# Denominator path of the chunked linear attention: the query-times-cumulative-key product moved from Pool to Vector, and the denominator matmuls, drain and reciprocals moved into the value/Hadamard loop

A Trainium2 kernel in raw Bass, reviewed for correctness before it was run.

## The reference

~~~python
import numpy as np
import jax
import jax.numpy as jnp
def _softmax(x, axis=-1):
    return jax.nn.softmax(x, axis=axis)
def _gelu(x):
    return jax.nn.gelu(x, approximate=True)
def _silu(x):
    return jax.nn.silu(x)
def _sigmoid(x):
    return jax.nn.sigmoid(x)
def _layernorm(x, axis=-1, eps=1e-05):
    m = jnp.mean(x, axis=axis, keepdims=True)
    v = jnp.var(x, axis=axis, keepdims=True)
    return (x - m) / jnp.sqrt(v + eps)
def _scatter_add(tgt, idx, src, axis=0):
    return tgt.at[idx].add(src)
def _segment_sum(src, seg, n):
    return jax.ops.segment_sum(src, seg, n)
kernel_name = 'mk_prb_d1_jaxref_r2_124443'
def setup_inputs(seed: int=0):
    np.random.seed(seed)
    _w = jnp.asarray
    def _L0_attn_setup():
        import jax, jax.numpy as jnp
        import numpy as np
        NUM_HEADS = 16
        EPS = 1e-06
        CHUNK = 128
        key = jax.random.key(seed)
        ks = jax.random.split(key, 6)
        B, T, E = (4, 1024, 512)
        s = 0.02
        x = jax.random.normal(ks[0], (B, T, E), jnp.float32)
        Wq = jax.random.normal(ks[1], (E, E), jnp.float32) * s
        Wk = jax.random.normal(ks[2], (E, E), jnp.float32) * s
        Wv = jax.random.normal(ks[3], (E, E), jnp.float32) * s
        Wp = jax.random.normal(ks[4], (E, E), jnp.float32) * s
        bp = jnp.zeros((E,), jnp.float32)
        return {'x': x, 'Wq': Wq, 'Wk': Wk, 'Wv': Wv, 'Wp': Wp, 'bp': bp}
    _L0_attn_in = _L0_attn_setup()
    def _L0_ffn_setup():
        import jax, jax.numpy as jnp
        import numpy as np
        IN_FEATURES = 512
        ACT_BITS = 4
        def _hadamard(size: int) -> np.ndarray:
            h = np.array([[1.0]], dtype=np.float64)
            while h.shape[0] < size:
                h = np.block([[h, h], [h, -h]])
            return (h / np.sqrt(size)).astype(np.float32)
        def _quantize_activations(x, bits=ACT_BITS):
            pos = 2 ** (bits - 1) - 1
            neg = 2 ** (bits - 1)
            scale = jnp.clip(jnp.max(jnp.abs(jax.lax.stop_gradient(x)), axis=-1, keepdims=True), 1e-05) / pos
            q = jnp.clip(jnp.round(x / scale), -neg, pos) * scale
            return x + jax.lax.stop_gradient(q - x)
        def _ternary_quantize_ste(w):
            scale = jnp.clip(jnp.mean(jnp.abs(jax.lax.stop_gradient(w)), axis=1, keepdims=True), 1e-05)
            n = w / scale
            tern = jnp.where(n > 0.5, 1.0, jnp.where(n < -0.5, -1.0, 0.0))
            q = tern * scale
            return w + jax.lax.stop_gradient(q - w)
        key = jax.random.key(seed)
        k1, k2 = jax.random.split(key)
        x = jax.random.normal(k1, (8, 4096, IN_FEATURES), dtype=jnp.float32)
        bound = 1.0 / np.sqrt(IN_FEATURES)
        weight = jax.random.uniform(k2, (512, IN_FEATURES), dtype=jnp.float32, minval=-bound, maxval=bound)
        return {'x': x, 'weight': weight}
    _L0_ffn_in = _L0_ffn_setup()
    _d = {'L0_attn_x': _L0_attn_in['x'], 'L0_attn_Wq': _L0_attn_in['Wq'], 'L0_attn_Wk': _L0_attn_in['Wk'], 'L0_attn_Wv': _L0_attn_in['Wv'], 'L0_attn_Wp': _L0_attn_in['Wp'], 'L0_attn_bp': _L0_attn_in['bp'], 'L0_ffn_weight': _L0_ffn_in['weight']}
    _x0 = _d['L0_attn_x']
    _d['L0_attn_x'] = jax.random.normal(jax.random.fold_in(jax.random.key(seed), 1), (8, 2048, 512), dtype=_x0.dtype)
    del _x0
    return _d
def reference(L0_attn_x, L0_attn_Wq, L0_attn_Wk, L0_attn_Wv, L0_attn_Wp, L0_attn_bp, L0_ffn_weight):
    def _L0_attn_ref(x, Wq, Wk, Wv, Wp, bp):
        import jax, jax.numpy as jnp
        import numpy as np
        NUM_HEADS = 16
        EPS = 1e-06
        CHUNK = 128
        B, T, E = x.shape
        H = NUM_HEADS
        D = E // H
        N = T // CHUNK
        q = x @ Wq.T
        k = x @ Wk.T
        v = x @ Wv.T
        def split_heads(t):
            return t.reshape(B, T, H, D).transpose(0, 2, 1, 3).reshape(B, H, N, CHUNK, D)
        phi_q = jax.nn.elu(split_heads(q)) + 1.0
        phi_k = jax.nn.elu(split_heads(k)) + 1.0
        vh = split_heads(v)
        kv = jnp.einsum('bhncd,bhnce->bhnde', phi_k, vh)
        zk = phi_k.sum(axis=3)
        S_prev = jnp.concatenate([jnp.zeros_like(kv[:, :, :1]), jnp.cumsum(kv, axis=2)[:, :, :-1]], axis=2)
        Z_prev = jnp.concatenate([jnp.zeros_like(zk[:, :, :1]), jnp.cumsum(zk, axis=2)[:, :, :-1]], axis=2)
        A = jnp.einsum('bhncd,bhnsd->bhncs', phi_q, phi_k)
        mask = jnp.tril(jnp.ones((CHUNK, CHUNK), bool))
        A = jnp.where(mask, A, 0.0)
        num = jnp.einsum('bhncs,bhnse->bhnce', A, vh) + jnp.einsum('bhncd,bhnde->bhnce', phi_q, S_prev)
        den = A.sum(-1) + jnp.einsum('bhncd,bhnd->bhnc', phi_q, Z_prev) + EPS
        y = num / den[..., None]
        y = y.reshape(B, H, T, D).transpose(0, 2, 1, 3).reshape(B, T, E)
        return y @ Wp.T + bp
    def _L0_ffn_ref(x, weight):
        import jax, jax.numpy as jnp
        import numpy as np
        IN_FEATURES = 512
        ACT_BITS = 4
        def _hadamard(size: int) -> np.ndarray:
            h = np.array([[1.0]], dtype=np.float64)
            while h.shape[0] < size:
                h = np.block([[h, h], [h, -h]])
            return (h / np.sqrt(size)).astype(np.float32)
        def _quantize_activations(x, bits=ACT_BITS):
            pos = 2 ** (bits - 1) - 1
            neg = 2 ** (bits - 1)
            scale = jnp.clip(jnp.max(jnp.abs(jax.lax.stop_gradient(x)), axis=-1, keepdims=True), 1e-05) / pos
            q = jnp.clip(jnp.round(x / scale), -neg, pos) * scale
            return x + jax.lax.stop_gradient(q - x)
        def _ternary_quantize_ste(w):
            scale = jnp.clip(jnp.mean(jnp.abs(jax.lax.stop_gradient(w)), axis=1, keepdims=True), 1e-05)
            n = w / scale
            tern = jnp.where(n > 0.5, 1.0, jnp.where(n < -0.5, -1.0, 0.0))
            q = tern * scale
            return w + jax.lax.stop_gradient(q - w)
        H = jnp.asarray(_hadamard(IN_FEATURES))
        xh = x @ H
        xq = _quantize_activations(xh)
        wq = _ternary_quantize_ste(weight)
        return jnp.einsum('bsi,oi->bso', xq, wq)
    x = L0_attn_x
    xn = _layernorm(x, axis=-1)
    x = x + _L0_attn_ref(xn, L0_attn_Wq, L0_attn_Wk, L0_attn_Wv, L0_attn_Wp, L0_attn_bp) + _L0_ffn_ref(xn, L0_ffn_weight)
    return x
_drawn_inputs = setup_inputs
def setup_inputs(seed=0):
    import zlib
    import numpy as np
    out = dict(_drawn_inputs(seed))
    spreads = {'L0_attn_bp': (0.0, 0.1)}
    factors = {'L0_attn_Wq': 8.0, 'L0_attn_Wk': 8.0, 'L0_attn_Wv': 4.774, 'L0_attn_Wp': 4.756}
    for name, (base, spread) in spreads.items():
        noise = np.random.default_rng([zlib.crc32(name.encode()), seed]).standard_normal(out[name].shape)
        drawn = base * np.exp(spread * noise) if base else spread * noise
        out[name] = jnp.asarray(drawn.astype(out[name].dtype))
    for name, factor in factors.items():
        out[name] = (out[name] * factor).astype(out[name].dtype)
    return out
~~~

## The kernel before

This version passed the check below.

Parts that the change does not touch are left out, as marked.

~~~python
from contextlib import ExitStack
import concourse.bass as bass
from concourse import mybir
ALU = mybir.AluOpType
ACT = mybir.ActivationFunctionType
AXIS = mybir.AxisListType
ISA_MAX = bass.bass_isa.ReduceOp.max
F32 = mybir.dt.float32
F16 = mybir.dt.float16
U32 = mybir.dt.uint32
P = 128
E = 512
HEAD_DIM = 32
KC = E // P
HPB = P // HEAD_DIM
CHUNK = 128
STACK = 3 * HEAD_DIM
STACK_DMAS = 3 * HPB
TILES = 4
GROUP = TILES * CHUNK
LN_EPS = 1e-5
DEN_EPS = 1e-6
Q_MAX = 7.0
ABS_MIN = 1e-5
X_SCALE = 1024.0
W_SCALE = 256.0
V_SCALE = 2.0 ** -13
ROUND_LOW = 1536.0
ROUND = 1.5 * 2.0 ** 23 + 0x6600
HAD = float(1.0 / E ** 0.5)
def layer_kernel(nc, x, w_q, w_k, w_v, w_p, b_p, w_ffn, had128, out):
# ... lines 32 to 36 left out
    with ExitStack() as ctx:
        def sb(name, shape, dt):
            return ctx.enter_context(nc.sbuf_tensor(name, shape, dt))
        def sem(name):
            return ctx.enter_context(nc.semaphore(name))
# ... lines 42 to 78 left out
        xt_lo = sb("xt_lo", [P, KC, GROUP], F16)
        phi_e = sb("phi_e", [P, 2, GROUP], F32)
        phi_z = sb("phi_z", [P, 2, GROUP], F32)
        phi_q = sb("phi_q", [P, KC, GROUP], F32)
        phi_k = sb("phi_k", [P, KC, GROUP], F32)
        q_parts16 = xn[:, :, :].bitcast(F16).rearrange("p t (s e) -> p (t s) e", s=2)
        q_hi, q_lo = q_parts16[:, 0:KC, :], q_parts16[:, KC:2 * KC, :]
        k_hi, k_lo = sb("k_hi", [P, KC, GROUP], F16), sb("k_lo", [P, KC, GROUP], F16)
        q_stack = sb("q_stack", [P, KC, HPB, GROUP], F16)
        k_stack = sb("k_stack", [P, KC, HPB, GROUP], F16)
        v_tok = sb("v_tok", [P, TILES, E], F32)
        k_tok = sb("k_tok", [P, 2, E], F32)
        a_sb = sb("a_sb", [P, KC, HPB * CHUNK], F32)
        s_sum = sb("s_sum", [P, E], F32)
        s_diag = sb("s_diag", [P, 2, E], F32)
        z_cum = sb("z_cum", [P, KC, GROUP], F32)
        z_carry = sb("z_carry", [P, KC], F32)
        z_last = sb("z_last", [P, KC], F32)
        qz = z_cum
        DEN_REP = HEAD_DIM // HPB
        den = sb("den", [P, GROUP], F32)
        den_rows = nc.dram_tensor("den_rows", (KC * HPB, GROUP), F32, kind="Internal").ap()
        den_inv = z_cum
        y_sb = sb("y_sb", [P, 1, E], F32)
        y_hi = sb("y_hi", [P, 2, E], F16)
# ... lines 104 to 118 left out
        u_low16 = u_round[:, :, :].bitcast(F16).rearrange("p t (e two) -> p t e two", two=2)[:, :, :, 0]
        tern_neg = z_cum[:, :, :]
        ws_diag = phi_e[:, 0, :].rearrange("p (c n) -> p c n", c=KC)
        def bank(name):
            return ctx.enter_context(nc.psum_tensor(name, [P, E], F32))
        ps_t = [bank("ps_t0"), bank("ps_t1")]
        ps_t1_f16 = ps_t[1][:].bitcast(F16)[:, 0:E]
        ps_p = [bank("ps_p0"), bank("ps_p1")]
        ps_y = [bank("ps_y0"), bank("ps_y1")]
        ps_kv, ps_o = bank("ps_kv"), bank("ps_o")
        w_loaded = [sem(f"w_loaded{i}") for i in range(5)]
# ... lines 130 to 156 left out
        u_ready = sem("u_ready")
        zc_ready = sem("zc_ready")
        z_ready = sem("z_ready")
        qz_ready = sem("qz_ready")
        kt_full = sem("kt_full")
        ktok_ready = sem("ktok_ready")
        kv_full = sem("kv_full")
        s_ready = sem("s_ready")
        sdiag_ready = sem("sdiag_ready")
        den_full = sem("den_full")
        den_ready = sem("den_ready")
        inv_ready = sem("inv_ready")
        inv_stored = sem("inv_stored")
        inv_loaded = sem("inv_loaded")
        a_ready = sem("a_ready")
# ... lines 172 to 194 left out
        def cols(j):
            return slice(j * CHUNK, (j + 1) * CHUNK)
        block = ctx.enter_context(nc.Block())
        @block.sync
        def _(sp):
# ... lines 200 to 208 left out
            def step(i, first, last):
# ... lines 210 to 222 left out
                wait(sp, inv_loaded, 16 * HPB * i)
                sp.wait_ge(inv_ready, 2 * (i + 1))
                sp.dma_start(den_rows, den[0:P:DEN_REP, :]).then_inc(inv_stored, 16)
                sp.wait_ge(inv_stored, 16 * (i + 1))
                for h in range(HPB):
                    sp.dma_start(den_inv[h * HEAD_DIM:(h + 1) * HEAD_DIM, :, :],
                                 den_rows[h:KC * HPB:HPB, :].unsqueeze(0).broadcast_to([HEAD_DIM, KC, GROUP])
                                 ).then_inc(inv_loaded, 16)
                if not last:
# ... lines 232 to 239 left out
        def _(pool):
# ... lines 241 to 246 left out
            for h in range(HPB):
                rows = slice(h * HEAD_DIM, (h + 1) * HEAD_DIM)
                pool.wait_ge(const_pool, 5 + h)
                pool.memset(head_block[rows, rows], 1.0).then_inc(const_pool, 1)
# ... lines 251 to 259 left out
            def layer_norm_rstd(i):
# ... lines 261 to 263 left out
                pool.wait_ge(ln_rstd, 2 * i + 1)
                pool.tensor_tensor(shift[:], mean_neg[:], rstd[:], ALU.mult).then_inc(ln_rstd, 1)
            def residual(i):
                pool.wait_ge(x_loaded, 16 * (i + 1))
                for t in range(TILES):
                    pool.tensor_tensor(xb[:, t, :], x_in[:, t, :], bp_row[:], ALU.add).then_inc(xb_ready, 1)
            def add_residual(i, t):
                pool.wait_ge(both_ready, TILES * i + t + 1)
                pool.tensor_tensor(xb[:, t, :], both[:, 0, :], xb[:, t, :], ALU.add).then_inc(o_ready, 1)
            layer_norm_rstd(0)
            pool.wait_ge(bp_loaded, 16)
            pool.wait_ge(wsr_done, 1)
            def step(i, first, last):
                for phi, hi, lo, hi_ready, lo_ready in ((phi_q, q_hi, q_lo, qhi_ready, qlo_ready),
                                                        (phi_k, k_hi, k_lo, khi_ready, klo_ready)):
                    if phi is phi_k:
                        wait(pool, k_stacked, STACK_DMAS * 16 * i)
                    for m in range(KC):
                        pool.wait_ge(hi_ready, KC * i + m + 1)
                        pool.tensor_tensor(lo[:, m, :], phi[:, m, :], hi[:, m, :], ALU.subtract).then_inc(lo_ready, 1)
                        if phi is phi_q and m == 3 and not first:
                            add_residual(i - 1, TILES - 1)
                pool.wait_ge(zc_ready, 2 * (i + 1))
                for m in range(KC):
                    pool.tensor_tensor(qz[:, m, :], z_cum[:, m, :], phi_q[:, m, :], ALU.mult).then_inc(qz_ready, 1)
                if not first:
                    pool.wait_ge(o_stored, 16 * i)
                residual(i)
                def y_low(j):
                    pool.wait_ge(yhi_ready, TILES * i + j + 1)
                    wait(pool, wp_full, TILES * i + j - 1)
                    pool.tensor_tensor(y_lo[:, j % 2, :], y_sb[:, 0, :], y_hi[:, j % 2, :],
                                       ALU.subtract).then_inc(ylo_ready, 1)
                for j in range(TILES):
                    pool.wait_ge(s_ready, 5 * i + j + 1)
                    wait(pool, y_full, TILES * i + j - 1)
                    pool.tensor_tensor(
                        s_diag[:, j % 2, :].rearrange("p (c n) -> p c n", c=KC),
                        s_sum[:, :].rearrange("p (c n) -> p c n", c=KC),
                        head_block[:, :].unsqueeze(1).broadcast_to([P, KC, P]), ALU.mult).then_inc(sdiag_ready, 1)
                    if j:
                        y_low(j - 1)
                    if j == 2 and not last:
                        layer_norm_rstd(i + 1)
                    pool.wait_ge(ffn_drained, TILES * i + j + 1)
                    pool.tensor_tensor(ffn[:, j % 2, :], ffn[:, j % 2, :], ws_row[:], ALU.mult).then_inc(ffn_ready, 1)
                    if j > 1:
                        add_residual(i, j - 2)
# ... lines 312 to 316 left out
        def _(act):
            act.wait_ge(signs_loaded, 16)
            for a in range(2):
                for b in range(2):
                    sign = -1.0 if a & b else 1.0
                    act.activation(had[:, a, b * P:(b + 1) * P], signs[:, 0, :], ACT.Copy, scale=sign).then_inc(had_done, 1)
            act.wait_ge(w_scales, 12)
# ... lines 324 to 332 left out
            act.wait_ge(wsr_full, 1)
            act.activation(ws_row[:], ps_y[1][:], ACT.Copy).then_inc(wsr_done, 1)
            def high_part(i, t):
                act.wait_ge(xt_full, TILES * i + t + 1)
# ... lines 337 to 339 left out
            def layer_norm_apply(i, t):
                if t == 0:
                    act.wait_ge(ln_rstd, 2 * (i + 1))
                    wait(act, q_stacked, STACK_DMAS * 16 * i)
                act.activation(xn[:, t, :], x_in[:, t, :], ACT.Identity, scale=rstd[:, t:t + 1],
                               bias=shift[:, t:t + 1]).then_inc(xn_ready, 1)
            for t in range(TILES):
                layer_norm_apply(0, t)
            for t in range(TILES):
                high_part(0, t)
            def step(i, first, last):
                def phi_high(w, m):
                    ready, hi, hi_ready = ((q_ready, q_hi, qhi_ready), (k_ready, k_hi, khi_ready))[w]
                    phi = (phi_q, phi_k)[w]
                    if w == 1 and m == 0:
                        wait(act, k_stacked, STACK_DMAS * 16 * i)
                    act.wait_ge(ready, KC * i + m + 1)
                    act.activation(hi[:, m, :], phi[:, m, :], ACT.Copy).then_inc(hi_ready, 1)
                for w, (full, parts, ready) in enumerate(((q_full, q_parts, q_ready), (k_full, k_parts, k_ready))):
                    for m in range(KC):
# ... lines 360 to 362 left out
                        elif w == 1 or m >= 2:
                            act.wait_ge(ready, KC * i + m - 1)
                        else:
                            wait(act, k_ready, KC * i + m - 1)
                        act.activation(phi_e[:, m % 2, :], ps_p[m % 2][:], ACT.Relu,
                                       scale=g_neg[:, w:w + 1]).then_inc(parts, 1)
                        act.activation(phi_z[:, m % 2, :], ps_p[m % 2][:], ACT.Identity,
                                       scale=g_qk[:, w:w + 1], bias=phi_scale[:, w:w + 1]).then_inc(parts, 1)
                        act.wait_ge(parts, 3 * (KC * i + m) + 1)
                        act.activation(phi_e[:, m % 2, :], phi_e[:, m % 2, :], ACT.Exp,
                                       scale=-1.0).then_inc(parts, 1)
                        if w == 1 and m == 0:
                            phi_high(0, KC - 1)
                        elif m:
                            phi_high(w, m - 1)
                def keys_by_token(j):
                    act.wait_ge(kt_full, TILES * i + j + 1)
                    wait(act, kv_full, TILES * i + j - 1)
                    act.activation(k_tok[:, j % 2, :], ps_t[0][:], ACT.Copy).then_inc(ktok_ready, 1)
                wait(act, y_full, TILES * i)
                for t in range(TILES):
                    act.wait_ge(v_full, TILES * i + t + 1)
                    act.activation(v_tok[:, t, :], ps_p[0][:], ACT.Copy, scale=V_SCALE).then_inc(v_ready, 1)
                    if t == 0:
                        phi_high(1, KC - 1)
                    if t == TILES - 1:
                        keys_by_token(0)
                    act.wait_ge(u_full, TILES * i + t + 1)
                    wait(act, u_sums, 2 * (TILES * i + t))
                    act.activation(u_half[:], ps_p[1][:, E // 2:], ACT.Copy).then_inc(u_half_ready, 1)
                def y_high(j):
                    act.wait_ge(y_ready, TILES * i + j + 1)
                    wait(act, wp_full, TILES * i + j - 1)
                    act.activation(y_hi[:, j % 2, :], y_sb[:, 0, :], ACT.Copy).then_inc(yhi_ready, 1)
                for j in range(TILES):
                    if j:
                        keys_by_token(j)
                    else:
                        act.wait_ge(den_full, i + 1)
                        wait(act, inv_stored, 16 * i)
                        act.activation(den[:], ps_y[1][:], ACT.Identity, bias=eps_scaled[:, 0:1]).then_inc(den_ready, 1)
                    if j == TILES - 1 and not last:
                        for t in range(TILES - 1):
                            layer_norm_apply(i + 1, t)
                    act.wait_ge(qt_full, TILES * i + j + 1)
                    wait(act, ffn_full, TILES * i + j - 1)
                    act.activation(qt[:, j % 2, :], ps_t1_f16, ACT.Copy, bias=-ROUND_LOW).then_inc(qt_ready, 1)
                    if j == TILES - 1 and not last:
                        high_part(i + 1, 0)
                        layer_norm_apply(i + 1, TILES - 1)
                        high_part(i + 1, 1)
                    if j:
                        y_high(j - 1)
                    act.wait_ge(ffn_full, TILES * i + j + 1)
                    act.wait_ge(u_small, 5 * (TILES * i + j + 1))
                    wait(act, both_ready, TILES * i + j - 1)
                    act.activation(ffn[:, j % 2, :], ps_o[:], ACT.Copy,
                                   scale=tok_scale[:, j:j + 1]).then_inc(ffn_drained, 1)
                if not last:
# ... lines 422 to 426 left out
        def _(dve):
# ... lines 428 to 434 left out
            dve.wait_ge(tern_done, 1)
            dve.tensor_scalar(f_scale[:], f_abs[:], 1.0 / E, ABS_MIN, ALU.mult, ALU.max).then_inc(tern_done, 1)
            dve.wait_ge(tern_done, 2)
            dve.tensor_scalar(f_half[:, 0, :], f_scale[:], 0.5, None, ALU.mult).then_inc(tern_done, 1)
            dve.tensor_scalar(f_half[:, 1, :], f_scale[:], -0.5, None, ALU.mult).then_inc(tern_done, 1)
            dve.wait_ge(tern_done, 4)
            for c in range(KC):
# ... lines 442 to 448 left out
            for c in range(KC):
                dve.tensor_scalar(ws_diag[:, c, :], ident[:], f_scale[:, c:c + 1], None, ALU.mult).then_inc(wsd_done, 1)
            dve.wait_ge(w_max_done, 1)
            dve.tensor_scalar(w_abs[:], w_pow[:], 2.0 ** -100, None, ALU.max).then_inc(w_scales, 1)
# ... lines 453 to 455 left out
            dve.wait_ge(w_scales, 2)
            dve.reciprocal(w_abs[:], w_pow[:]).then_inc(w_scales, 1)
            dve.wait_ge(w_scales, 3)
            dve.tensor_scalar(w_inv[:], w_abs[:], W_SCALE, None, ALU.mult).then_inc(w_scales, 1)
            dve.tensor_scalar(phi_scale[:], w_pow[:, 0:2], 2.0 ** -10, None, ALU.max).then_inc(w_scales, 1)
            dve.tensor_scalar(g_neg[:], w_pow[:, 0:2], -1.0 / (W_SCALE * X_SCALE), None, ALU.mult).then_inc(w_scales, 1)
            dve.tensor_scalar(g_out[:], w_pow[:, 2:3], 1.0 / (W_SCALE * X_SCALE * V_SCALE * W_SCALE), None,
                              ALU.mult).then_inc(w_scales, 1)
            dve.wait_ge(w_scales, 7)
            dve.tensor_tensor(g_out[:], g_out[:], w_pow[:, 3:4], ALU.mult).then_inc(w_scales, 1)
            dve.reciprocal(g_qk[:], phi_scale[:]).then_inc(w_scales, 1)
            dve.wait_ge(w_scales, 9)
            dve.tensor_scalar(phi_scale[:], g_qk[:], 16.0, None, ALU.mult).then_inc(w_scales, 1)
            dve.wait_ge(w_scales, 10)
            dve.scalar_tensor_tensor(out=g_qk[:], in0=w_pow[:, 0:2], scalar=1.0 / (W_SCALE * X_SCALE),
                                     in1=phi_scale[:], op0=ALU.mult, op1=ALU.mult).then_inc(w_scales, 1)
            dve.scalar_tensor_tensor(out=eps_scaled[:], in0=phi_scale[:, 0:1], scalar=DEN_EPS,
                                     in1=phi_scale[:, 1:2], op0=ALU.mult, op1=ALU.mult).then_inc(w_scales, 1)
            dve.wait_ge(w_scales, 12)
            n = 0
            for w, (hi, lo) in enumerate(((wq_hi, wq_lo), (wk_hi, wk_lo), (wv_hi, wv_lo), (wp_hi, wp_lo))):
                for k in range(KC):
                    dve.wait_ge(wt_hi, n + 1)
                    dve.scalar_tensor_tensor(out=lo[:, k, :], in0=ps_p[n % 2][:], scalar=w_inv[:, w:w + 1],
                                             in1=hi[:, k, :], op0=ALU.mult, op1=ALU.subtract).then_inc(wt_lo, 1)
                    n += 1
            def layer_norm_stats(i, t):
# ... lines 483 to 485 left out
            def layer_norm_variance(i):
# ... lines 487 to 490 left out
                dve.tensor_scalar(var_eps[:], mv[:, :, 1], LN_EPS, None, ALU.add).then_inc(ln_stats, 1)
                dve.tensor_scalar(mean_neg[:], mv[:, :, 0], -1.0, None, ALU.mult).then_inc(ln_stats, 1)
            def add_projections(i, t):
                dve.wait_ge(wp_full, TILES * i + t + 1)
                dve.wait_ge(ffn_ready, TILES * i + t + 1)
                wait(dve, o_ready, TILES * i + t)
                dve.scalar_tensor_tensor(out=both[:, 0, :], in0=ps_o[:], scalar=g_out[:, 0:1],
                                         in1=ffn[:, t % 2, :], op0=ALU.mult, op1=ALU.add).then_inc(both_ready, 1)
            def low_part(i, t):
                dve.wait_ge(xhi_ready, TILES * i + t + 1)
                dve.scalar_tensor_tensor(out=xt_lo[:, :, cols(t)], in0=ps_t[t % 2][:].rearrange("p (c n) -> p c n", c=KC),
                                         scalar=X_SCALE, in1=xt_hi[:, :, cols(t)],
                                         op0=ALU.mult, op1=ALU.subtract).then_inc(xlo_ready, 1)
            for t in range(TILES):
                layer_norm_stats(0, t)
            dve.wait_ge(ln_stats, TILES)
            dve.memset(z_carry[:], 0.0).then_inc(const_dve, 1)
            layer_norm_variance(0)
            for t in range(TILES):
                low_part(0, t)
            def step(i, first, last):
                wait(dve, s_ready, 5 * i)
                dve.tensor_scalar(s_sum[:], s_sum[:], carry_on[:, bass.ds(i, 1)], None, ALU.mult).then_inc(s_ready, 1)
                source = z_carry if first else z_last
                dve.tensor_scalar(z_carry[:], source[:], carry_on[:, bass.ds(i, 1)], None, ALU.mult).then_inc(zc_ready, 1)
                wait(dve, y_full, TILES * i)
                wait(dve, qz_ready, KC * i)
                for w, (phi, parts, ready) in enumerate(((phi_q, q_parts, q_ready), (phi_k, k_parts, k_ready))):
                    for m in range(KC):
                        dve.wait_ge(parts, 3 * (KC * i + m + 1))
                        dve.scalar_tensor_tensor(out=phi[:, m, :], in0=phi_e[:, m % 2, :], scalar=phi_scale[:, w:w + 1],
                                                 in1=phi_z[:, m % 2, :], op0=ALU.mult, op1=ALU.max).then_inc(ready, 1)
                        if w == 1:
                            if m == 0:
                                dve.wait_ge(zc_ready, 2 * i + 1)
                                wait(dve, y_ready, TILES * i)
                            dve.wait_ge(k_ready, KC * i + m + 1)
                            dve.tensor_tensor_scan(z_cum[:, m, :], phi_k[:, m, :], phi_k[:, m, :], z_carry[:, m:m + 1],
                                                   ALU.add, ALU.bypass).then_inc(z_ready, 1)
                        if w == 0 and m == 3 and not first:
                            add_projections(i - 1, TILES - 1)
                dve.wait_ge(z_ready, KC * (i + 1))
                dve.tensor_copy(z_last[:], z_cum[:, :, GROUP - 1]).then_inc(zc_ready, 1)
                def butterfly(t):
                    dve.wait_ge(u_half_ready, TILES * i + t + 1)
                    dve.tensor_tensor(u_round[:, t, 0:E // 2], ps_p[1][:, 0:E // 2], u_half[:], ALU.add).then_inc(u_sums, 1)
                    dve.tensor_tensor(u_round[:, t, E // 2:], ps_p[1][:, 0:E // 2], u_half[:],
                                      ALU.subtract).then_inc(u_sums, 1)
                def quantise(t):
                    at = TILES * i + t
                    dve.wait_ge(u_sums, 2 * (at + 1))
                    dve.tensor_reduce(u_abs[:, t:t + 1], u_round[:, t, :], AXIS.X, ALU.max,
                                      apply_absolute_value=True).then_inc(u_small, 1)
                    dve.wait_ge(u_small, 5 * at + 1)
                    dve.tensor_scalar(u_max[:, t:t + 1], u_abs[:, t:t + 1], HAD / X_SCALE, ABS_MIN,
                                      ALU.mult, ALU.max).then_inc(u_small, 1)
                    dve.wait_ge(u_small, 5 * at + 2)
                    dve.reciprocal(u_inv[:, t:t + 1], u_max[:, t:t + 1]).then_inc(u_small, 1)
                    dve.wait_ge(u_small, 5 * at + 3)
                    dve.tensor_scalar(u_mul[:, t:t + 1], u_inv[:, t:t + 1], Q_MAX * HAD / X_SCALE, None,
                                      ALU.mult).then_inc(u_small, 1)
                    dve.tensor_scalar(tok_scale[:, t:t + 1], u_max[:, t:t + 1], 1.0 / Q_MAX, None,
                                      ALU.mult).then_inc(u_small, 1)
                    dve.wait_ge(u_small, 5 * at + 5)
                    dve.tensor_scalar(u_round[:, t, :], u_round[:, t, :], u_mul[:, t:t + 1], ROUND,
                                      ALU.mult, ALU.add).then_inc(u_ready, 1)
                wait(dve, qt_full, TILES * i)
                for t in range(TILES):
                    butterfly(t)
                    if t < TILES - 1:
                        quantise(t)
                def mask_scores(j, m):
                    dve.wait_ge(a_full, KC * (TILES * i + j) + m + 1)
                    if m == 0:
                        wait(dve, y_full, TILES * i + j)
                    dve.tensor_tensor(a_sb[:, m, :].rearrange("p (h n) -> p h n", h=HPB),
                                      ps_p[m % 2][:].rearrange("p (h n) -> p h n", h=HPB),
                                      causal[:, :].unsqueeze(1).broadcast_to([P, HPB, CHUNK]),
                                      ALU.mult).then_inc(a_ready, 1)
                def reciprocals(half):
                    if half == 0:
                        dve.wait_ge(den_ready, i + 1)
                    at = slice(half * (GROUP // 2), (half + 1) * (GROUP // 2))
                    dve.reciprocal(den[:, at], den[:, at]).then_inc(inv_ready, 1)
                def divide(j):
                    dve.wait_ge(y_full, TILES * i + j + 1)
                    if j == 0:
                        dve.wait_ge(inv_loaded, 16 * HPB * (i + 1))
                    wait(dve, ylo_ready, TILES * i + j)
                    dve.tensor_tensor(y_sb[:, 0, :].rearrange("p (c n) -> p c n", c=KC),
                                      ps_y[j % 2][:].rearrange("p (c n) -> p c n", c=KC),
                                      den_inv[:, :, cols(j)], ALU.mult).then_inc(y_ready, 1)
                mask_scores(0, 0)
                mask_scores(0, 1)
                for j in range(TILES):
                    mask_scores(j, 2)
                    mask_scores(j, 3)
                    if j == TILES - 1 and not last:
                        low_part(i + 1, 0)
                        low_part(i + 1, 1)
                    if j == 0:
                        reciprocals(0)
                    dve.wait_ge(kv_full, TILES * i + j + 1)
                    dve.wait_ge(sdiag_ready, TILES * i + j + 1)
                    dve.wait_ge(s_ready, 5 * i + j + 1)
                    if j == 2 and not last:
                        dve.wait_ge(ln_stats, 10 * (i + 1) + TILES)
                    dve.tensor_tensor(s_sum[:], ps_kv[:], s_sum[:], ALU.add).then_inc(s_ready, 1)
                    if j == 2 and not last:
                        layer_norm_variance(i + 1)
                    if j == 0:
                        reciprocals(1)
                    if j:
                        divide(j - 1)
                    if j == 1:
                        quantise(TILES - 1)
                    if j < TILES - 1:
                        mask_scores(j + 1, 0)
                        mask_scores(j + 1, 1)
                    if j == 1 and not last:
                        for t in range(TILES):
                            layer_norm_stats(i + 1, t)
                    if j in (1, 2):
                        add_projections(i, j - 1)
                    if j == TILES - 1:
                        if not last:
                            low_part(i + 1, 2)
                            low_part(i + 1, 3)
                        divide(j)
                        add_projections(i, j - 1)
# ... lines 621 to 623 left out
        def _(pe):
# ... lines 625 to 640 left out
            pe.wait_ge(wsd_done, KC)
            pe.matmul(ps_y[1][:], ones[:], phi_e[:, 0, :], start=True, stop=True).then_inc(wsr_full, 1)
            def transpose_x(i, t):
                pe.wait_ge(xn_ready, TILES * i + t + 1)
                if t >= 2:
                    pe.wait_ge(xlo_ready, TILES * i + t - 1)
                elif isinstance(i, int) and i == 0:
                    pe.wait_ge(ternt_done, KC)
                else:
                    pe.wait_ge(ktok_ready if t == 0 else qt_ready, TILES * i)
                for k in range(KC):
                    last_t = pe.transpose(ps_t[t % 2][:, cols(k)], xn[:, t, k * P:(k + 1) * P], ident[:])
# ... lines 653 to 663 left out
            def project_out(i, t):
                pe.wait_ge(yhi_ready, TILES * i + t + 1)
                pe.wait_ge(ylo_ready, TILES * i + t + 1)
                if t < TILES - 1:
                    pe.wait_ge(ffn_drained, TILES * i + t + 2)
                else:
                    pe.wait_ge(both_ready, TILES * i + t)
                split_product(ps_o[:], [
                    (y[:, t % 2, m * P:(m + 1) * P], wt[:, m, :]) for m in range(KC)
                    for y, wt in ((y_hi, wp_hi), (y_hi, wp_lo), (y_lo, wp_hi))]).then_inc(wp_full, 1)
            def step(i, first, last):
                pe.wait_ge(xlo_ready, TILES * (i + 1))
                for (hi, lo), full, w in (((wq_hi, wq_lo), q_full, 0), ((wk_hi, wk_lo), k_full, 1)):
                    for m in range(KC):
                        if w == 0 and m < 2:
                            wait(pe, a_ready, TILES * KC * i)
                        elif w == 1 and m < 2:
                            pe.wait_ge(q_parts, 3 * (KC * i + m + 2) + 2)
                        else:
                            pe.wait_ge(q_parts if w == 0 else k_parts, 3 * (KC * i + m - 2) + 2)
                        mc = slice(m * P, (m + 1) * P)
                        split_product(ps_p[m % 2][:], [
                            (wt[:, k, mc], xt[:, k, :]) for k in range(KC)
                            for wt, xt in ((hi, xt_hi), (hi, xt_lo), (lo, xt_hi))]).then_inc(full, 1)
                        if w == 0 and m == 2 and not first:
                            project_out(i - 1, TILES - 1)
                def denominators():
                    pe.wait_ge(qz_ready, KC * (i + 1))
                    wait(pe, y_ready, TILES * i)
                    for m in range(KC):
                        mm = pe.matmul(ps_y[1][m * HEAD_DIM:(m + 1) * HEAD_DIM, :], head_block[:, 0:P:HPB],
                                       qz[:, m, :], start=True, stop=True, skip_group_check=True)
                    mm.then_inc(den_full, 1)
                def transpose_k(j):
                    if j == 0:
                        pe.wait_ge(k_ready, KC * (i + 1))
                        pe.wait_ge(xlo_ready, TILES * (i + 1))
                    else:
                        pe.wait_ge(ktok_ready, TILES * i + j)
                    for m in range(KC):
                        last_t = pe.transpose(ps_t[0][:, m * P:(m + 1) * P], phi_k[:, m, cols(j)], ident[:])
                    last_t.then_inc(kt_full, 1)
                for t in range(TILES):
                    if t == 0:
                        pe.wait_ge(k_parts, 3 * (KC * i + 2) + 2)
                    else:
                        pe.wait_ge(v_ready, TILES * i + t)
                    split_product(ps_p[0][:], [
                        (xt[:, k, cols(t)], wt[:, k, :]) for k in range(KC)
                        for xt, wt in ((xt_hi, wv_hi), (xt_hi, wv_lo), (xt_lo, wv_hi))]).then_inc(v_full, 1)
                    if t == 0:
                        pe.wait_ge(k_parts, 3 * (KC * i + 3) + 2)
                    else:
                        pe.wait_ge(u_sums, 2 * (TILES * i + t))
                    if t == TILES - 1:
                        transpose_k(0)
                    for half in range(2):
                        mm = split_product(ps_p[1][:, half * (E // 2):(half + 1) * (E // 2)], [
                            (xt[:, 2 * half + k, cols(t)], had[:, k, :]) for k in range(2)
                            for xt in (xt_hi, xt_lo)])
                    mm.then_inc(u_full, 1)
                def scores(j, m):
                    if j == 0 and m == 0:
                        pe.wait_ge(v_ready, TILES * (i + 1))
                    elif j == 0 and m == 1:
                        pe.wait_ge(u_sums, 2 * TILES * (i + 1))
                    else:
                        pe.wait_ge(a_ready, KC * (TILES * i + j) + m - 1)
                    for h in range(HPB):
                        mm = pe.matmul(ps_p[m % 2][:, h * CHUNK:(h + 1) * CHUNK], k_stack[0:STACK, m, h, cols(j)],
                                       q_stack[0:STACK, m, h, cols(j)], start=True, stop=True)
                    mm.then_inc(a_full, 1)
                pe.wait_ge(q_stacked, STACK_DMAS * 16 * (i + 1))
                pe.wait_ge(k_stacked, STACK_DMAS * 16 * (i + 1))
                scores(0, 0)
                denominators()
                for j in range(TILES):
                    pe.wait_ge(ktok_ready, TILES * i + j + 1)
                    pe.wait_ge(s_ready, 5 * i + j + 1)
                    for m in range(KC):
                        mc = slice(m * P, (m + 1) * P)
                        mm = pe.matmul(ps_kv[:, mc], k_tok[:, j % 2, mc], v_tok[:, j, mc], start=True, stop=True)
                    mm.then_inc(kv_full, 1)
                    if j == 0:
                        scores(0, 1)
                    pe.wait_ge(u_ready, TILES * i + j + 1)
                    if j:
                        pe.wait_ge(qt_ready, TILES * i + j)
                    for k in range(KC):
                        last_t = pe.transpose(ps_t1_f16[:, cols(k)], u_low16[:, j, k * P:(k + 1) * P], ident16[:])
                    last_t.then_inc(qt_full, 1)
                    scores(j, 2)
                    if j == TILES - 1 and not last:
                        transpose_x(i + 1, 0)
# ... lines 758 to 763 left out
                    elif j == 1:
                        pe.wait_ge(ffn_drained, TILES * i + 1)
                    else:
                        pe.wait_ge(both_ready, TILES * i + j - 1)
                    for k in range(KC):
# ... lines 769 to 772 left out
                    if j == 1:
                        pe.wait_ge(den_ready, i + 1)
                    wait(pe, y_ready, TILES * i + j - 1)
                    for m in range(KC):
                        mc = slice(m * P, (m + 1) * P)
                        pe.matmul(ps_y[j % 2][:, mc], s_diag[:, j % 2, mc], phi_q[:, m, cols(j)],
                                  start=(m == 0), stop=False, skip_group_check=True)
                    for m in range(KC):
                        pe.wait_ge(a_ready, KC * (TILES * i + j) + m + 1)
                        for h in range(HPB):
                            rows = slice(h * HEAD_DIM, (h + 1) * HEAD_DIM)
                            mm = pe.matmul(ps_y[j % 2][rows, m * P:(m + 1) * P],
                                           v_tok[:, j, m * P + h * HEAD_DIM:m * P + (h + 1) * HEAD_DIM],
                                           a_sb[:, m, h * CHUNK:(h + 1) * CHUNK],
# ... lines 787 to 799 left out
_INS = ["L0_attn_x", "L0_attn_Wq", "L0_attn_Wk", "L0_attn_Wv", "L0_attn_Wp", "L0_attn_bp", "L0_ffn_weight"]
def kernel(**inputs):
# ... lines 802 to 807 left out
    for name in _INS:
        a = _np.ascontiguousarray(inputs[name])
        arrays[f"in_{name}_dram"] = a
        args.append(nc.dram_tensor(f"in_{name}_dram", a.shape, _mybir.dt.from_np(a.dtype), kind="ExternalInput").ap())
    had128 = _np.array([[-1.0 if bin(a & b).count("1") % 2 else 1.0 for b in range(128)] for a in range(128)],
                       dtype=_np.float32)
    arrays["in_had128_dram"] = had128
    args.append(nc.dram_tensor("in_had128_dram", had128.shape, _mybir.dt.float32, kind="ExternalInput").ap())
    shape = inputs["L0_attn_x"].shape
    args.append(nc.dram_tensor("out_0_dram", shape, _mybir.dt.float32, kind="ExternalOutput").ap())
# ... lines 818 to 821 left out
~~~

## The change

The change takes the product of `z_cum` and `phi_q` off the Pool engine and does it on Vector right after each scan, saving the last scan column to `z_last` first. With `qz` ready earlier, the denominator matmuls, their Scalar drain and the two reciprocal halves move into the `t` loop that projects values and computes the Hadamard transform. The DRAM round trip that spreads the reciprocals over heads then starts well before the first `divide`. `zc_ready` now counts five per step instead of two.

~~~diff
--- before.py
+++ after.py
@@ -282,11 +282,8 @@
                         pool.wait_ge(hi_ready, KC * i + m + 1)
                         pool.tensor_tensor(lo[:, m, :], phi[:, m, :], hi[:, m, :], ALU.subtract).then_inc(lo_ready, 1)
                         if phi is phi_q and m == 3 and not first:
                             add_residual(i - 1, TILES - 1)
-                pool.wait_ge(zc_ready, 2 * (i + 1))
-                for m in range(KC):
-                    pool.tensor_tensor(qz[:, m, :], z_cum[:, m, :], phi_q[:, m, :], ALU.mult).then_inc(qz_ready, 1)
                 if not first:
                     pool.wait_ge(o_stored, 16 * i)
                 residual(i)
                 def y_low(j):
@@ -389,19 +386,19 @@
                         keys_by_token(0)
                     act.wait_ge(u_full, TILES * i + t + 1)
                     wait(act, u_sums, 2 * (TILES * i + t))
                     act.activation(u_half[:], ps_p[1][:, E // 2:], ACT.Copy).then_inc(u_half_ready, 1)
+                    if t == 1:
+                        act.wait_ge(den_full, i + 1)
+                        wait(act, inv_stored, 16 * i)
+                        act.activation(den[:], ps_y[1][:], ACT.Identity, bias=eps_scaled[:, 0:1]).then_inc(den_ready, 1)
                 def y_high(j):
                     act.wait_ge(y_ready, TILES * i + j + 1)
                     wait(act, wp_full, TILES * i + j - 1)
                     act.activation(y_hi[:, j % 2, :], y_sb[:, 0, :], ACT.Copy).then_inc(yhi_ready, 1)
                 for j in range(TILES):
                     if j:
                         keys_by_token(j)
-                    else:
-                        act.wait_ge(den_full, i + 1)
-                        wait(act, inv_stored, 16 * i)
-                        act.activation(den[:], ps_y[1][:], ACT.Identity, bias=eps_scaled[:, 0:1]).then_inc(den_ready, 1)
                     if j == TILES - 1 and not last:
                         for t in range(TILES - 1):
                             layer_norm_apply(i + 1, t)
                     act.wait_ge(qt_full, TILES * i + j + 1)
@@ -513,25 +510,25 @@
                 dve.tensor_scalar(s_sum[:], s_sum[:], carry_on[:, bass.ds(i, 1)], None, ALU.mult).then_inc(s_ready, 1)
                 source = z_carry if first else z_last
                 dve.tensor_scalar(z_carry[:], source[:], carry_on[:, bass.ds(i, 1)], None, ALU.mult).then_inc(zc_ready, 1)
                 wait(dve, y_full, TILES * i)
-                wait(dve, qz_ready, KC * i)
                 for w, (phi, parts, ready) in enumerate(((phi_q, q_parts, q_ready), (phi_k, k_parts, k_ready))):
                     for m in range(KC):
                         dve.wait_ge(parts, 3 * (KC * i + m + 1))
                         dve.scalar_tensor_tensor(out=phi[:, m, :], in0=phi_e[:, m % 2, :], scalar=phi_scale[:, w:w + 1],
                                                  in1=phi_z[:, m % 2, :], op0=ALU.mult, op1=ALU.max).then_inc(ready, 1)
                         if w == 1:
                             if m == 0:
-                                dve.wait_ge(zc_ready, 2 * i + 1)
+                                dve.wait_ge(zc_ready, 5 * i + 1)
                                 wait(dve, y_ready, TILES * i)
                             dve.wait_ge(k_ready, KC * i + m + 1)
                             dve.tensor_tensor_scan(z_cum[:, m, :], phi_k[:, m, :], phi_k[:, m, :], z_carry[:, m:m + 1],
                                                    ALU.add, ALU.bypass).then_inc(z_ready, 1)
+                            dve.wait_ge(z_ready, KC * i + m + 1)
+                            dve.tensor_copy(z_last[:, m:m + 1], z_cum[:, m, GROUP - 1:]).then_inc(zc_ready, 1)
+                            dve.tensor_tensor(qz[:, m, :], z_cum[:, m, :], phi_q[:, m, :], ALU.mult).then_inc(qz_ready, 1)
                         if w == 0 and m == 3 and not first:
                             add_projections(i - 1, TILES - 1)
-                dve.wait_ge(z_ready, KC * (i + 1))
-                dve.tensor_copy(z_last[:], z_cum[:, :, GROUP - 1]).then_inc(zc_ready, 1)
                 def butterfly(t):
                     dve.wait_ge(u_half_ready, TILES * i + t + 1)
                     dve.tensor_tensor(u_round[:, t, 0:E // 2], ps_p[1][:, 0:E // 2], u_half[:], ALU.add).then_inc(u_sums, 1)
                     dve.tensor_tensor(u_round[:, t, E // 2:], ps_p[1][:, 0:E // 2], u_half[:],
@@ -553,26 +550,28 @@
                                       ALU.mult).then_inc(u_small, 1)
                     dve.wait_ge(u_small, 5 * at + 5)
                     dve.tensor_scalar(u_round[:, t, :], u_round[:, t, :], u_mul[:, t:t + 1], ROUND,
                                       ALU.mult, ALU.add).then_inc(u_ready, 1)
+                def reciprocals(half):
+                    if half == 0:
+                        dve.wait_ge(den_ready, i + 1)
+                    at = slice(half * (GROUP // 2), (half + 1) * (GROUP // 2))
+                    dve.reciprocal(den[:, at], den[:, at]).then_inc(inv_ready, 1)
                 wait(dve, qt_full, TILES * i)
                 for t in range(TILES):
                     butterfly(t)
                     if t < TILES - 1:
                         quantise(t)
+                    if t in (1, 2):
+                        reciprocals(t - 1)
                 def mask_scores(j, m):
                     dve.wait_ge(a_full, KC * (TILES * i + j) + m + 1)
                     if m == 0:
                         wait(dve, y_full, TILES * i + j)
                     dve.tensor_tensor(a_sb[:, m, :].rearrange("p (h n) -> p h n", h=HPB),
                                       ps_p[m % 2][:].rearrange("p (h n) -> p h n", h=HPB),
                                       causal[:, :].unsqueeze(1).broadcast_to([P, HPB, CHUNK]),
                                       ALU.mult).then_inc(a_ready, 1)
-                def reciprocals(half):
-                    if half == 0:
-                        dve.wait_ge(den_ready, i + 1)
-                    at = slice(half * (GROUP // 2), (half + 1) * (GROUP // 2))
-                    dve.reciprocal(den[:, at], den[:, at]).then_inc(inv_ready, 1)
                 def divide(j):
                     dve.wait_ge(y_full, TILES * i + j + 1)
                     if j == 0:
                         dve.wait_ge(inv_loaded, 16 * HPB * (i + 1))
@@ -587,20 +586,16 @@
                     mask_scores(j, 3)
                     if j == TILES - 1 and not last:
                         low_part(i + 1, 0)
                         low_part(i + 1, 1)
-                    if j == 0:
-                        reciprocals(0)
                     dve.wait_ge(kv_full, TILES * i + j + 1)
                     dve.wait_ge(sdiag_ready, TILES * i + j + 1)
                     dve.wait_ge(s_ready, 5 * i + j + 1)
                     if j == 2 and not last:
                         dve.wait_ge(ln_stats, 10 * (i + 1) + TILES)
                     dve.tensor_tensor(s_sum[:], ps_kv[:], s_sum[:], ALU.add).then_inc(s_ready, 1)
                     if j == 2 and not last:
                         layer_norm_variance(i + 1)
-                    if j == 0:
-                        reciprocals(1)
                     if j:
                         divide(j - 1)
                     if j == 1:
                         quantise(TILES - 1)
@@ -721,8 +716,10 @@
                         mm = split_product(ps_p[1][:, half * (E // 2):(half + 1) * (E // 2)], [
                             (xt[:, 2 * half + k, cols(t)], had[:, k, :]) for k in range(2)
                             for xt in (xt_hi, xt_lo)])
                     mm.then_inc(u_full, 1)
+                    if t == 1:
+                        denominators()
                 def scores(j, m):
                     if j == 0 and m == 0:
                         pe.wait_ge(v_ready, TILES * (i + 1))
                     elif j == 0 and m == 1:
@@ -735,9 +732,8 @@
                     mm.then_inc(a_full, 1)
                 pe.wait_ge(q_stacked, STACK_DMAS * 16 * (i + 1))
                 pe.wait_ge(k_stacked, STACK_DMAS * 16 * (i + 1))
                 scores(0, 0)
-                denominators()
                 for j in range(TILES):
                     pe.wait_ge(ktok_ready, TILES * i + j + 1)
                     pe.wait_ge(s_ready, 5 * i + j + 1)
                     for m in range(KC):
~~~

## The check

The check is the build for the chip, then a run in the instruction-level simulator with its race detector on. The run must end, and the outputs must be finite and agree with the reference within bounds. The ways it can end:

A. it passes
B. a data race: two accesses to the same memory (SBUF, PSUM or DRAM) that nothing orders, a PSUM bank conflict among them
C. a semaphore race: a wait that different increments can meet, or an increment or clear that is not ordered with a wait and can change what the wait sees
D. deadlock or hang: instructions wait on each other for ever, whether the build finds the cycle, the simulator stops, or the run times out
E. NaN or inf turns up in an output or on the way
F. wrong values: finite, but they differ from the reference by more than the check allows
G. a read of memory that was never written or still holds another tile's data, or an access out of bounds
H. the build refuses the kernel: no space, an operand or instruction that the hardware rules do not allow, or a check of the builder such as low-precision accumulation
I. the chip stops the program with an error

## The review, before the run

**`z_cum`, `qz` and `den_inv` (one buffer): highest risk.** For each `m`, Vector scans into `z_cum[:, m, :]`, waits `z_ready >= KC*i+m+1`, copies the last column to `z_last`, then overwrites the row with `qz`.
- The scan result is waited for before both readers.
- Between the copy's read and the in-place write there is no wait. This is a write after a read on one in-order queue, so the later write cannot overtake the read. This is the place that deserves the least trust, because it depends on how strictly the detector treats one engine.
- The next writer of the buffer is the `den_inv` DMA. It follows `inv_stored`, `inv_ready`, Vector's reciprocals, `den_ready`, `den_full` and so PE's reads of `qz`.
- The next step's scan waits `y_ready >= TILES*i`, after the last `divide`.

**`phi_q` read by Vector.** Vector wrote it, so a completion wait is needed.
- ACT's `phi_high(0, 0..2)` wait `q_ready` before the `k` activations of `m=0`, and Vector waits those through `k_parts`.
- `phi_high(0, 3)` precedes the `k` activations of `m=1`. So `qz` row 0 is covered for `q` rows 0 to 2, and rows 1 to 3 for all.

**Removed `wait(dve, qz_ready, KC * i)`.** It also covered Pool's `lo` subtractions, which read `phi_q` and `phi_k`. These still finish first. The low parts feed the stacks, PE waits `q_stacked` and `k_stacked` before any score, and Vector keeps `wait(dve, y_full, TILES * i)`. The stack DMAs' own waits are in omitted lines the change leaves alone.

**`zc_ready`.** It gets one increment for `z_carry` and four for `z_last`, so five per step. The wait `5*i+1` is met exactly by this step's `z_carry`. At i=1 that is 6, and at i=31 it is 156. Pool's old wait is gone with its consumer. All increments come from Vector in order.

**`z_last` into the next `z_carry`.** No direct wait on `5*(i+1)` exists. The `qz` of `m=3` follows the copy on the same queue, PE waits `qz_ready >= KC*(i+1)`, and the result returns to Vector through `den_full` and `den_ready`. Vector's own later `u_sums` waits also pass it. The reverse hazard is closed by the `5*i+1` wait before the first copy.

**`ps_y[1]`.** PE's `denominators()` waits `y_ready >= TILES*i`, so `divide(3)` of the previous step has read the bank. ACT drains it after `den_full`. The next write, at `j == 1`, still waits `den_ready`. No other engine touches the bank in between, so there is no bank conflict. The four matmuls write separate 32-partition quadrants with `start=True`, as before.

**`head_block` on PE.** `qz_ready` is no longer raised by Pool. Pool's memsets still precede `layer_norm_rstd(0)`; `ln_rstd`, `xn_ready` and `xlo_ready` carry that to PE.

**`den`.** ACT still waits `inv_stored >= 16*i` before writing. The reciprocals wait `den_ready`, and both halves run once, at `t=1` and `t=2`, giving `inv_ready` two per step. SP's `2*(i+1)` holds. `den_rows` reuse keeps its `inv_loaded` wait.

**Deadlock trace at `t=1`.**
- PE finishes u(1) after Vector's butterfly(0), then needs `qz_ready`, which Vector gave before the butterflies.
- ACT issues u_half(1), then waits `den_full`, which PE supplies without waiting on that ACT drain.
- Vector runs butterfly(1) and quantise(1), then waits `den_ready`.
- PE's v(2) needs `v_ready` for t=1, which ACT has already issued. No cycle closes, and SP is not in the loop except for the previous step's store.

**Pool running earlier.** `residual(i)` still waits `o_stored` and `x_loaded`. `s_diag` keeps its `s_ready` and `y_full` waits.

**Shapes and numerics.** `z_cum[:, m, GROUP - 1:]` is [P, 1], matching `z_last[:, m:m+1]`. The product is the same fp32 operation, and both inputs start at partition 0. An fp32 `tensor_tensor` stays at 1× per the Trainium skill's page "VectorE: DVE Perf Modes", so the exact in-place write is safe.

Chances: A 83%, B 8%, C 2%, D 3%, E 1%, F 1%, G 1%, H 1%, I 0%.

Forecast: A

## The result

The version failed with a data race.

~~~text
RaceCondition: Single-core race (core 0)
WRITE(z_cum) without proper synchronization with prior op READ(z_cum) which is DVE instruction #73, but this WRITE is only synchronized with DVE instructions through #72.
Prior Instruction I-1192 : DVE TensorCopy wait:S[z_ready]>=1 out=[dt.float32@z_last_set:[[4, 128], [1, 1]]] in=[dt.float32@z_cum_set+511:[[2048, 128], [1, 1]]]  update:S[zc_ready]++1
Current Instruction I-1193 : DVE TensorTensor out=[dt.float32@z_cum_set:[[2048, 128], [1, 512]]] in=[dt.float32@z_cum_set:[[2048, 128], [1, 512]], dt.float32@phi_q_set:[[2048, 128], [1, 512]]] op=AluOpType.mult  update:S[qz_ready]++1
~~~

## The repair

A later version passed the same check. Against the failing version:

~~~diff
--- before.py
+++ after.py
@@ -519,18 +519,19 @@
                         if w == 1:
                             if m == 0:
                                 dve.wait_ge(zc_ready, 5 * i + 1)
                                 wait(dve, y_ready, TILES * i)
                             dve.wait_ge(k_ready, KC * i + m + 1)
                             dve.tensor_tensor_scan(z_cum[:, m, :], phi_k[:, m, :], phi_k[:, m, :], z_carry[:, m:m + 1],
                                                    ALU.add, ALU.bypass).then_inc(z_ready, 1)
                             dve.wait_ge(z_ready, KC * i + m + 1)
                             dve.tensor_copy(z_last[:, m:m + 1], z_cum[:, m, GROUP - 1:]).then_inc(zc_ready, 1)
+                            dve.wait_ge(zc_ready, 5 * i + m + 2)
                             dve.tensor_tensor(qz[:, m, :], z_cum[:, m, :], phi_q[:, m, :], ALU.mult).then_inc(qz_ready, 1)
                         if w == 0 and m == 3 and not first:
                             add_projections(i - 1, TILES - 1)
                 def butterfly(t):
                     dve.wait_ge(u_half_ready, TILES * i + t + 1)
                     dve.tensor_tensor(u_round[:, t, 0:E // 2], ps_p[1][:, 0:E // 2], u_half[:], ALU.add).then_inc(u_sums, 1)
                     dve.tensor_tensor(u_round[:, t, E // 2:], ps_p[1][:, 0:E // 2], u_half[:],
                                       ALU.subtract).then_inc(u_sums, 1)
                 def quantise(t):
~~~

## Why

**The fault.** In the `w == 1` branch, three Vector instructions touch the same row of one buffer, because `qz = z_cum`:

- `dve.tensor_tensor_scan(z_cum[:, m, :], ...)` writes the row and raises `z_ready`.
- `dve.tensor_copy(z_last[:, m:m + 1], z_cum[:, m, GROUP - 1:]).then_inc(zc_ready, 1)` reads element 511 of it.
- `dve.tensor_tensor(qz[:, m, :], z_cum[:, m, :], phi_q[:, m, :], ALU.mult)` overwrites all 512 elements.

`dve.wait_ge(z_ready, KC * i + m + 1)` stands before the copy, so it orders the scan before both later instructions. Nothing waits for the copy before the multiply. The copy raises `zc_ready`, but no line between the two waits on it.

**How the message arises.** The copy is printed with `wait:S[z_ready]>=1` and reads `z_cum_set+511`. Offset 511 means `m = 0`, and `KC*i + m + 1 = 1` then gives `i = 0`, so this is the first trip. The multiply I-1193 is printed with no wait and writes `[[2048, 128], [1, 512]]` from offset 0, which includes element 511.

The detector places the copy at DVE #73 and finds the multiply ordered only through #72. By the code, #72 is the scan whose `z_ready` had just been waited for. The overlap is a write after a read on one engine, and the detector does not take queue position as proof that the read has finished.

**What the earlier version had.** There the multiply ran on Pool behind `pool.wait_ge(zc_ready, 2 * (i + 1))`. The two increments of a step were the `z_carry` scaling and the `z_last` copy. That wait therefore held the overwrite until the copy had completed. The change deleted it and put no equivalent wait on Vector.

**The repair.** One line is added: `dve.wait_ge(zc_ready, 5 * i + m + 2)`. The arithmetic is exact:

- Earlier steps give `5*i`, and this step's `z_carry` scaling gives `5*i + 1`.
- The copies for `m = 0..3` give `5*i + 2` to `5*i + 5`.
- So the wait at trip `m` is met only by that trip's own copy. At `i = 0, m = 0` the value is 2.

The line adds a real completion wait between the read and the overwrite, so it supplies the missing ordering and does not merely hide the fault from the detector. It cannot deadlock, since the copy that meets it is already issued and depends on nothing later.

**What has nothing to do with it.** The repair changes nothing else, and the check then passed. This clears the five-per-step `zc_ready` count, the removed `wait(dve, qz_ready, KC * i)`, the early `denominators()`, the moved drain into `den` and the moved `reciprocals`, as far as this check can tell. The exact in-place overlap of the multiply with its own input is untouched as well.

**Not settled.** The run stopped at the first report. By the same lines, the pair for `m = 1..3` and in later steps lacks the wait too, but no run shows those reports. Saving all four last columns first and multiplying afterwards, behind one wait, would also order them (not run).

## On a chip

Harm on the chip looks unlikely, but nothing shown measures this case: the Trainium skill's "VectorE: DVE Perf Modes" reports stale same-engine reads after writes, not writes overtaking earlier reads. The Vector queue is in order, the copy reads one element per partition, and by the code element 511 is the last one that the multiply writes. If the write did come first, `z_last` would take a product with `phi_q`, and the next step's `z_carry`, which is `z_last` times a column of `carry_on`, would be wrong unless that column is zero.

## The review in hindsight

The review found the exact pair and called it the place deserving the least trust. It still closed it with: "This is a write after a read on one in-order queue, so the later write cannot overtake the read." Resting a pass on that assumes the detector accepts Vector's issue order as proof that the copy's read has finished, which no line of the code supports.

The code pointed the other way. The deleted `pool.wait_ge(zc_ready, 2 * (i + 1))` counted the `z_last` copy as its second increment, so it guarded this very overwrite. The review dismissed it with "Pool's old wait is gone with its consumer", although the consumer had only moved to Vector.

The review was also inconsistent. For `z_last`, where Vector reads it into `z_carry` and later overwrites it, it credited a wait: "The reverse hazard is closed by the `5*i+1` wait before the first copy." The same rule applied to `z_cum` would have left the hazard open and argued for more than 8% on B.

## What to carry to other kernels

When an instruction moves onto the engine that produces its inputs, list every access the deleted cross-engine wait covered, reads included, and re-create each that no other wait already covers as a wait or an explicit drain on the new engine. An in-place compute write that follows another compute instruction's read of only part of the same bytes on the same engine needs a wait or an explicit drain that shows the reader has finished, such as a wait on its own increment: this check's race detector does not accept queue order for such a pair. A wait for the earlier writer does not cover a reader issued after that wait.
